# A change to a kernel

A Trainium2 kernel in raw Bass. Each change is traced through the code before it is run; then its result is given, and at the end why.

## The inputs

From the reference program:

~~~python
kernel_name = 'mk_flamingo_gated_d2_seqx_r2_d05e49'
~~~

The reference program's inputs, by name, type and shape:

~~~text
x: float32 [2, 2048, 512]
ctx_1024: float32 [2, 77, 512]
mask_BxS2_bf0: bool [2, 77]
g_xattn: float32 [2]
g_ffn: float32 [2]
L0_xattn_W: float32 [512, 512]
L0_xattn_b: float32 [512]
L0_ffn_w_up: float32 [2048, 512]
L0_ffn_w_down: float32 [512, 2048]
L1_xattn_Wq: float32 [512, 512]
L1_xattn_bq: float32 [512]
L1_xattn_Wkv: float32 [512, 1024]
L1_xattn_bkv: float32 [1024]
L1_xattn_Wout: float32 [512, 512]
L1_xattn_bout: float32 [512]
L1_ffn_gate_w: float32 [2048, 512]
L1_ffn_up_w: float32 [2048, 512]
L1_ffn_down_w: float32 [512, 2048]
L1_ffn_s_in: float32 [1]
L1_ffn_s_in_down: float32 [1]
~~~

## The kernel

This version passes the check below. Parts that the changes do not touch are left out, as marked.

~~~python
import numpy as np
import concourse.bass as bass
from concourse import mybir
from contextlib import ExitStack
F32, F16, BF16, F8 = mybir.dt.float32, mybir.dt.float16, mybir.dt.bfloat16, mybir.dt.float8e4
U8, U16, U32 = mybir.dt.uint8, mybir.dt.uint16, mybir.dt.uint32
ALU = mybir.AluOpType
ACT = mybir.ActivationFunctionType
AX = mybir.AxisListType
P = 128
B, S, D = 2, 2048, 512
M = 77
F = 2048
KD = D // P
KF = F // P
TILES = 4
T = TILES * P
GROUPS = B * S // T
HEADS, HD = 16, 32
HC = P // HD
NC = HEADS // HC
# ... lines 22 to 27 left out
FP4_PIECES = [(n, i) for n in range(3) for i in range(PIECES)]
QUANT_PARTS = 5
# ... lines 30 to 44 stand in the diff
TANH_UNITS = 4
# ... lines 46 to 59 left out
SLOT_Q = TILE_AT[-1] + 4
# ... lines 61 to 68 left out
PREP_SLOTS = SLOT_STATS1
# ... lines 70 to 82 stand in the diff
            return ctx.enter_context(nc.sbuf_tensor(name, shape, dt))
        w_up = sb("w_up", [P, KD, F], F8)
# ... lines 85 to 87 left out
        w_down = sb("w_down", [P, KF, D], BF16)
        w_q = [sb(f"w_q{i}", [P, KD, D], F16) for i in range(2)]
# ... lines 90 to 97 stand in the diff
        mrow = sb("mrow", [P, B, HC, M], BF16)
        borow = sb("borow", [P, D], F16)
        ident = sb("ident", [P, P], F32)
        ones = sb("ones", [P, 1], F32)
        powers = sb("powers", [P, 2, TILES], F32)
        def cols(name, n):
            return sb(name, [P, n], F32)
# ... lines 105 to 115 left out
        x3 = sb("x3", [P, TILES, D], F32)
        xt = [sb(f"xt{i}", [P, KD, T], F16) for i in range(2)]
        region = sb("region", [P, 2 * KF * T], F16)
        half = KF * T
        def f16_at(at, *dims):
            return region[:, at:at + dims[0] * dims[1]].rearrange("p (a b) -> p a b", a=dims[0])
        hn = [f16_at(i * 2 * F, 2, F) for i in range(2)]
        ht = [f16_at(half + i * 2 * F, 2, F).rearrange("p a (f t) -> p a f t", f=KF) for i in range(2)]
        stage_w = region[:, :].bitcast(F32)
# ... lines 125 to 145 stand in the diff
        stats = sb("stats", [P, 2, TILES, 6], F32)
        mv = sb("mv", [P, 2, TILES, 2], F32)
        ve, rstd = sb("ve", [P, 2, TILES], F32), sb("rstd", [P, 2, TILES], F32)
        rn, nm1, rs1, rr1 = (cols(n, TILES) for n in ("rn", "nm1", "rs1", "rr1"))
# ... lines 150 to 157 stand in the diff
        spare = pair[:, :, :].rearrange("p r f -> p (r f)").bitcast(F32)
        xqt = sb("xqt", [P, TILES, KD, P], BF16)
        hqt = sb("hqt", [P, KF, P], BF16)
        th = sb("th", [P, 2, D], F32)
# ... lines 162 to 179 left out
        spare_w = spare.rearrange("p (k d) -> p k d", k=KD)
# ... lines 181 to 194 stand in the diff
        sm = {n: ctx.enter_context(nc.semaphore("p_" + n)) for n in names}
        sg = {n: ctx.enter_context(nc.semaphore("g_" + n)) for n in per}
        def tile_at(n, lag):
            t, c = divmod(n - lag, NC)
            return t if c == NC - 1 and 0 <= t < TILES else None
# ... lines 200 to 206 stand in the diff
            eng.wait_ge(sg[name], g * per[name] + (per[name] if k is None else k) + ahead.get(name, 0))
        x_g_ap = x.rearrange("b (g t p) d -> g b p t d", t=TILES // B, p=P)
# ... lines 209 to 211 left out
        def _(sp):
            def load(dst, src, name):
                sp.dma_start(dst, src).then_inc(sm[name], 16)
# ... lines 215 to 233 left out
            sp.sem_inc(sg["stored"], ahead["stored"])
            load(wkv_s, chunks(wkv, KD), "loaded_kv")
            load(x3[0:M, 0:2, :], ctx_n, "loaded_kv")
# ... lines 237 to 242 stand in the diff
                load(stage_dn[i].rearrange("p (k d) -> p k d", k=KF // 2),
                     chunks(w_dn_t, KF)[:, i * KF // 2:(i + 1) * KF // 2, :], "loaded_dn")
            sp.wait_ge(sm["ctx_psum"], 3)
            load(stage_w.rearrange("p (k f) -> p k f", k=KD), chunks(w_up_t, KD), "loaded_up")
            load_x(0)
            sp.wait_ge(sm["split"], 1)
            for m, (n, i) in enumerate(FP4_PIECES):
                if m < 2:
                    sp.wait_ge(sm["ctx_done"], 2)
# ... lines 252 to 257 stand in the diff
                if n == 2:
                    sp.dma_start_transpose(w_down[:, :, i * P:(i + 1) * P], hq[:, :]).then_inc(sm["wt_done"], 16)
                else:
                    for t in range(TILES):
                        c = TILES * i + t
                        sp.dma_start_transpose((w_gate, w_gup)[n][:, :, c * P:(c + 1) * P],
                                               hq[:, t * D:(t + 1) * D]).then_inc(sm["wt_done"], 16)
# ... lines 265 to 271 left out
            for m, (n, i) in enumerate(FP4_PIECES):
                if m < 2:
                    sp.wait_ge(sm["wmax_part"], len(FP4_PIECES) - 1 + m)
                else:
                    sp.wait_ge(sm["piece_read"], m - 1)
# ... lines 277 to 279 left out
                if m in HT_AFTER:
# ... lines 281 to 286 stand in the diff
                    want(sp, "xqt", g, 16)
                sp.dma_start_transpose(xqt[:, 2 * h:2 * h + 2].rearrange("p t k c -> p (t k) c"),
                                       hq[:, 2 * h * D:2 * (h + 1) * D]).then_inc(sg["xqt"], 16)
# ... lines 290 to 299 left out
            def turns(g, g1):
# ... lines 301 to 306 left out
                if g1 is not None:
                    turn_ht(g1, 2)
                    turn_ht(g1, 3)
# ... lines 310 to 315 stand in the diff
                        turn_last(g, a)
            for g in range(GROUPS):
# ... lines 318 to 320 left out
        def _(pool):
# ... lines 322 to 329 left out
            eng.tensor_tensor(w_o[1][:, :, :], spare_w, w_o[0][:, :, :], ALU.subtract).then_inc(sm["wout_lo"], 1)
# ... lines 331 to 337 left out
            def root(stage, g):
                want(pool, f"var{stage}", g)
                eng.tensor_tensor(rstd[:, 0, :], ve[:, 0, :], powers[:, 0, :], ALU.pow).then_inc(sg[f"rstd{stage}"], 1)
            def root1(g, a):
                want(pool, "var1", g, a + 1)
                ts = slice(2 * a, 2 * a + 2)
                eng.tensor_tensor(rstd[:, 0, ts], ve[:, 0, ts], powers[:, 0, ts], ALU.pow).then_inc(sg["rstd1"], 1)
            def root4(g, a):
# ... lines 346 to 369 stand in the diff
                        ts = slice(2 * a, 2 * a + 2)
                        eng.tensor_tensor(rms[:, ts], ms[:, ts], powers[:, 1, ts], ALU.pow).then_inc(sg["rms"], 1)
# ... lines 372 to 386 left out
        def _(act):
# ... lines 388 to 405 left out
            def stage1(g, n):
                if (u := tile1_at(n, 1)) is not None:
                    x_hi(1, g, u)
                if (u := tile1_at(n, 3)) is not None:
                    want(act, "nm1", g, u + 1)
                    eng.activation(p1[:, u % 2, :], bank[u % 2][:, 0:M], ACT.Exp, bias=nm1[:, u:u + 1],
                                   accum_out=rs1[:, u:u + 1]).then_inc(sg["ex1"], 1)
                if (u := tile1_at(n, 4)) is not None:
                    want(act, "p1t", g, u + 1)
                    eng.activation(pt1[0][:, u % 2, :], bank[u % 2][0:M, P:2 * P], ACT.Copy).then_inc(sg["p1h"], 1)
# ... lines 416 to 418 left out
            def up(g, s):
                t, n = divmod(s, CHUNKS)
# ... lines 421 to 426 stand in the diff
                eng.activation(hn[0][:, t % 2, n * D:(n + 1) * D], bank[s % 2][:, :], ACT.Gelu).then_inc(sg["hh"], 1)
                want(act, "g32", g, s + 1)
                eng.activation(sq[:, :], g32[:, s % 2, :], ACT.Square,
                               accum_out=ssq[:, t, n:n + 1]).then_inc(sg["sq"], 1)
            def tanh4(g, u):
# ... lines 432 to 434 left out
                eng.activation(th[:, u % 2, :], bank[4][:, :], ACT.Tanh, scale=half_cg[:, :]).then_inc(sg["th"], 1)
            def silu4(g, u):
# ... lines 437 to 439 left out
                eng.activation(th[:, u % 2, :], bank[4][:, :], ACT.Silu, scale=cg[:, :]).then_inc(sg["th"], 1)
            def query(g, c):
# ... lines 442 to 472 stand in the diff
                        want(act, "out3", g, t)
                    eng.activation(ot[0], bank[3][:, :].rearrange("p (k t) -> p k t", k=KD),
                                   ACT.Copy).then_inc(sg["oth"], 1)
# ... lines 476 to 492 left out
            def phase_b(g, s4):
                for s in range(SLOTS):
# ... lines 495 to 500 left out
                    for t in T3_AT.get(s, ()):
# ... lines 502 to 511 stand in the diff
                phase_a(g, g + 1)
# ... lines 513 to 520 left out
        def _(dve):
            eng = nc.vector
            steps = [0]
            def done(ins):
                steps[0] += 1
                ins.then_inc(sm["dve_step"], 1)
            def settle():
                dve.wait_ge(sm["dve_step"], steps[0])
            def split(hi, lo, src):
# ... lines 530 to 539 stand in the diff
            for i in range(2):
                done(eng.tensor_copy(b0_two[:, :, i], b0[:, :]))
            dve.wait_ge(sm["ctx_psum"], 1)
# ... lines 543 to 548 left out
            for c in range(KD):
                src = bank[2 + c // 2][:, 256 * (c % 2):256 * (c % 2) + B * M].rearrange("p (b m) -> p b m", b=B)
# ... lines 551 to 555 left out
            done(eng.tensor_copy(crow[0:1], hi2[0:1]))
            dve.wait_ge(sm["loaded_q"], 16)
# ... lines 558 to 564 stand in the diff
                settle()
                split(vals0[0][:, b, :], vals0[1][:, b, :], sq[0:M, :])
# ... lines 567 to 570 left out
            for h in range(HC):
                done(eng.tensor_scalar(mrow[0:1, :, h, :], mask_b, -3e38, 10.0, ALU.mult, ALU.mult))
# ... lines 573 to 596 stand in the diff
                dve.wait_ge(sm[name], 16 * len(stages))
                dve.wait_ge(sm["wsum_all"], n)
# ... lines 599 to 799 left out
            def prepare(m, q):
# ... lines 801 to 807 left out
                if q == QUANT_PARTS - 1 and m:
# ... lines 809 to 845 stand in the diff
                        want(dve, "stored", g - 1)
                    eng.scalar_tensor_tensor(x3[:, t, :], bank[3][:, :], tg[:, 1:2], xb[:, t, :],
                                             ALU.mult, ALU.add).then_inc(sg["x3"], 1)
# ... lines 849 to 866 left out
            def phase_b(g, s4):
                if s4 is not None:
                    norm_stats(4, s4, (2, 3))
                for s in range(SLOTS):
# ... lines 871 to 889 left out
                    if SLOT_Q < s <= SLOT_Q + NC:
                        c = s - SLOT_Q - 1
                        want(dve, "qh", g, c + 1)
                        eng.tensor_tensor(qt[1][:, c, :], q32[:, c % 2, :], qt[0][:, c, :],
# ... lines 894 to 902 stand in the diff
                        for m, q in PREP_AT.get(s, []):
# ... lines 904 to 1002 left out
        def _(pe):
            mm, tr = nc.tensor.matmul, nc.tensor.transpose
            def product(out, pairs):
                for n, (lhs, rhs) in enumerate(pairs):
                    last = mm(out, lhs, rhs, start=(n == 0), stop=(n == len(pairs) - 1))
                return last
            pe.wait_ge(sm["loaded_w0t"], 2 * 16)
            for c in range(KD):
                cs = slice(c * P, (c + 1) * P)
                last = product(bank[6 + c // 2][:, 256 * (c % 2):256 * (c % 2) + B * M],
                               [(w0t_s[:, k, cs], ct[:, k, :]) for k in range(KD)])
            last.then_inc(sm["ctx_psum"], 1)
            pe.wait_ge(sm["loaded_w0"], 16)
            pe.wait_ge(sm["ctx_done"], 1)
            for c in range(KD):
                product(bank[2 + c // 2][:, 256 * (c % 2):256 * (c % 2) + B * M],
# ... lines 1019 to 1025 stand in the diff
            for b in range(B):
                last = product(bank[4 + b][0:M, :],
                               [(ct[:, k, b * M:(b + 1) * M], wkv_s[:, k, D:2 * D]) for k in range(KD)])
            last.then_inc(sm["ctx_psum"], 1)
# ... lines 1030 to 1039 stand in the diff
                elif stage == 3:
                    want(pe, "hh", g)
                for k in range(KD):
                    last = tr(state_bank(stage, t)[:, k * P:(k + 1) * P], xn[:, t, k * P:(k + 1) * P], ident[:, :])
                last.then_inc(sg[f"tr{stage}"], 1)
            def stage1(g, n):
# ... lines 1046 to 1054 left out
                if (u := tile1_at(n, 3)) is not None:
                    want(pe, "ex1", g, u + 1)
                    tr(bank[u % 2][0:M, P:2 * P], p1[:, u % 2, :], ident[:, :]).then_inc(sg["p1t"], 1)
                if (u := tile1_at(n, 5)) is not None:
                    b = u // 2
                    want(pe, "p1l", g, u + 1)
                    product(bank[u % 2][:, :], [(pt1[0][:, u % 2, :], vals0[0][:, b, :]),
                                                (pt1[0][:, u % 2, :], vals0[1][:, b, :]),
# ... lines 1063 to 1071 stand in the diff
                t, n = divmod(s, CHUNKS)
# ... lines 1073 to 1079 stand in the diff
                        want(pe, "xl2", g, t + 1)
                ts = slice(t * P, (t + 1) * P)
                for h in halves:
                    for k in range(h * KD // 2, (h + 1) * KD // 2):
                        for i in range(2):
                            last = mm(bank[s % 2][:, :], xt[i][:, k, ts], w_up[:, k, n * D:(n + 1) * D],
# ... lines 1086 to 1101 left out
            def gate_up(g, u):
                t, n = divmod(u, 4)
                ns = slice(n * D, (n + 1) * D)
                for i, (w, read) in enumerate(((w_gate, "hg"), (w_gup, "hid"))):
# ... lines 1106 to 1109 left out
                            want(pe, read, g, u)
# ... lines 1111 to 1123 stand in the diff
                if q == 0:
                    want(pe, "qh", g + 1)
                    want(pe, "hqt", g)
                for k in range(4 * q, 4 * q + 4):
                    last = mm(bank[3][:, :], hqt[:, k, :], w_down[:, k, :], start=(k == 0), stop=(k == KF - 1))
                if q == 3:
                    last.then_inc(sg["dn4"], 1)
            def query(g, c):
# ... lines 1132 to 1135 left out
                cs = slice(c * P, (c + 1) * P)
                product(bank[2 + c % 2][:, :],
                        [pr for k in range(KD) for pr in ((w_q[0][:, k, cs], xt[0][:, k, :]),
                                                          (w_q[0][:, k, cs], xt[1][:, k, :]),
                                                          (w_q[1][:, k, cs], xt[0][:, k, :]))]).then_inc(sg["qp"], 1)
# ... lines 1141 to 1187 stand in the diff
                        want(pe, "out4", g - 1)
# ... lines 1189 to 1195 stand in the diff
                            [pr for k in range(KD) for pr in ((ot[0][:, k, :], w_o[0][:, k, :]),
                                                              (ot[0][:, k, :], w_o[1][:, k, :]),
                                                              (ot[1][:, k, :], w_o[0][:, k, :]))]
                            + [(row_one[:, :], borow[:, :])]).then_inc(sg["out3"], 1)
# ... lines 1200 to 1207 left out
            def phase_b(g, s4):
                for s in range(SLOTS):
# ... lines 1210 to 1213 left out
                    for kind, k, halves in FILL_AT.get(s, ()):
                        if kind == "up":
                            up(g, k, halves)
                        else:
# ... lines 1218 to 1226 stand in the diff
                        query(g, s - SLOT_Q)
                    if s4 is not None and s in DOWN4_LAST:
# ... lines 1229 to 1234 stand in the diff
                phase_a(g, g + 1)
# ... lines 1236 to 1249 left out
def kernel(x, ctx_1024, mask_BxS2_bf0, g_xattn, g_ffn, L0_xattn_W, L0_xattn_b, L0_ffn_w_up, L0_ffn_w_down,
# ... lines 1251 to 1254 left out
    def rows(a, n):
# ... lines 1256 to 1258 left out
    ctx_1024 = np.asarray(ctx_1024)
# ... lines 1260 to 1266 stand in the diff
        w_up_t=np.asarray(L0_ffn_w_up).T, w_dn_t=np.asarray(L0_ffn_w_down).T,
        wq=L1_xattn_Wq, bq_c=by_chunk(np.asarray(L1_xattn_bq)),
# ... lines 1269 to 1275 stand in the diff
        ins[f"in_{name}"] = a
# ... lines 1277 to 1280 left out
~~~

## The check

Each version is built for the chip and then run in the instruction-level simulator with its race detector on. The run must end, and the outputs must be finite and agree with the reference within bounds. A version can fail by a data race, a semaphore race, a deadlock, NaN or inf, wrong values, a read of memory that it has not written, or a refusal by the build. The simulator fills memory that was never written with NaN and refuses most reads of bytes that still belong to an earlier tile.

## Change 1, to the kernel above

~~~diff
--- before.py
+++ after.py
@@ -30,15 +30,21 @@
 START1 = (0, 1, 6, 7)
 STATS1_AT = {2: (2,), 3: (3,)}
 NORM1_AT = 5
-LATE_QUANT, LATE_DOWN, LATE_OUT = 2, (4, 5, 6, 7), 8
+LATE_QUANT, LATE_DOWN, LATE_OUT = 0, (3, 4, 5, 6), 7
 VAR2_AT = START1[-1] + 7
 NORM2_AT = VAR2_AT + 2
 T2_AT = NORM2_AT + 1
 UPS_A = 8
-UP_AT = {T2_AT + 1 + i: i for i in range(UPS_A)}
-VAR4_AT = TILES * NC + 1
-X4_STEPS = {VAR4_AT + 2: (0, 1), VAR4_AT + 3: (2,), VAR4_AT + 4: (3,), VAR4_AT + 5: (4,)}
-STEPS = max(TILES * NC + 10, T2_AT + 1 + UPS_A)
+UP_AT = {T2_AT + 2 + i: i for i in range(UPS_A)}
+LAG_MX, LAG_S = 1, 5
+LAG_V = LAG_S + 2
+LAG_ON, LAG_OT, LAG_OTL, LAG_OUT, LAG_X3 = (LAG_V + i for i in (1, 2, 3, 4, 5))
+VAR4_AT = NC + NC - 1 + LAG_X3 + 1
+X4_STEPS = {VAR4_AT + 1: (0, 1), VAR4_AT + 2: (2,), VAR4_AT + 3: (3,), VAR4_AT + 4: (4,)}
+STEPS = TILES * NC + LAG_X3
+HE = HD + 1
+OA = HEADS // 2
+MXR = 48
 CHUNKS = F // D
 UP_SLOTS = TILES * CHUNKS
 TILE_AT = (1, 6, 11, 16)
@@ -70,13 +76,12 @@
 PREPS = [(m, q) for m in range(len(FP4_PIECES)) for q in range(2, QUANT_PARTS)]
 PREP_AT = {s: PREPS[len(PREPS) * s // PREP_SLOTS:len(PREPS) * (s + 1) // PREP_SLOTS] for s in range(PREP_SLOTS)}
 POOL_MS = {UPS_A + 5: 0, UP_SLOTS: 1}
-ROOT4_AFTER = UPS_A - 2
 HT_AFTER = {3: 0, 4: 1, 6: 2, 8: 3}
 WT_AT = [16 * (TILES * min(m, 2 * PIECES) + max(m - 2 * PIECES, 0)) for m in range(len(FP4_PIECES) + 1)]
 WT_DONE = WT_AT[-1]
 RADD = bass.bass_isa.ReduceOp.add
 RMAX = bass.bass_isa.ReduceOp.max
-def build(nc, x, ctx_t, ctx_n, mask, gates, s_in_r, w0, w0_t, b0_c, w_up_t, w_dn_t, wq, bq_c, wkv, bk_c,
+def build(nc, x, ctx_t, ctx_n, mask, gates, s_in_r, w0, w0_t, b0_c, w_up_t, w_dn_t, wq, bq_c, wkv, bk_c, mask_t,
           bv_r, wout, bout_r, gate_w, up_w, down_w, out):
     with ExitStack() as ctx:
         def sb(name, shape, dt):
@@ -90,8 +95,12 @@
         w_o = [sb(f"w_o{i}", [P, KD, D], F16) for i in range(2)]
         keys0 = [sb(f"keys0{i}", [P, KD, B, M], F16) for i in range(2)]
         vals0 = [sb(f"vals0{i}", [M, B, D], F16) for i in range(2)]
-        keys1 = [sb(f"keys1{i}", [P, B, NC, HC, M], F16) for i in range(2)]
-        vals1 = [sb(f"vals1{i}", [M, B, D], F16) for i in range(2)]
+        kst = sb("kst", [3 * HD, HEADS, B * M], F16)
+        vals1 = sb("vals1", [M, B, HEADS, HE], F16)
+        vals1_lo = sb("vals1_lo", [M, B, D], F16)
+        sel = sb("sel", [P, HEADS], BF16)
+        mx = sb("mx", [P, 2, P], BF16)
+        mask_u8, mcol = sb("mask_u8", [M, B], U8), sb("mcol", [M, B], F32)
         row_one = sb("row_one", [P, P], F16)
         crow = sb("crow", [P, B, M], F16)
         row_one_b = sb("row_one_b", [P, P], BF16)
@@ -125,21 +134,20 @@
         stage_dn = [w[:, :, :].rearrange("p k f -> p (k f)").bitcast(F32) for w in (w_gate, w_gup)]
         def f32_at(at, n):
             return region[:, at:at + 2 * n].bitcast(F32)
-        qt = [region[:, i * KD * T:(i + 1) * KD * T].rearrange("p (c t) -> p c t", c=NC) for i in range(2)]
-        q32 = f32_at(2 * KD * T, 2 * T).rearrange("p (r t) -> p r t", r=2)
-        at = 2 * KD * T + 4 * T
-        pt3 = [region[:, at + i * 2 * HC * P:at + (i + 1) * 2 * HC * P].rearrange("p (r h t) -> p r h t", r=2, h=HC)
+        qt = [region[:, i * 2 * F:i * 2 * F + F].rearrange("p (c t) -> p c t", c=NC) for i in range(2)]
+        p32 = f32_at(F, 2 * HC * P).rearrange("p (r n) -> p r n", r=2)
+        pt3 = [region[:, 3 * F + i * 2 * HC * P:3 * F + (i + 1) * 2 * HC * P].rearrange("p (r n) -> p r n", r=2)
                for i in range(2)]
         xn = f32_at(half, TILES * D).rearrange("p (t d) -> p t d", t=TILES)
-        at = half + 2 * TILES * D
-        p3 = f32_at(at, 2 * HC * M).rearrange("p (r h m) -> p r h m", r=2, h=HC)
-        at += 4 * HC * M
+        on3 = f32_at(2 * half - 4 * D, D)
         ot = [region[:, 2 * half - (2 - i) * D:2 * half - (1 - i) * D].rearrange("p (k t) -> p k t", k=KD)
               for i in range(2)]
-        assert at <= 2 * half - 2 * D
+        qs = sb("qs", [3 * HD, HEADS, T], F16)
         g32 = sb("g32", [P, 2, T], F32)
-        sq, acc = sb("sq", [P, T], F32), sb("acc", [P, T], F32)
-        on3 = acc[:, :]
+        q32 = g32
+        k_stage = [g32[:, :, :].rearrange("p a d -> p (a d)").bitcast(F16)[:, i * NC * B * M:(i + 1) * NC * B * M]
+                   .rearrange("p (c n) -> p c n", c=NC) for i in range(2)]
+        sq = sb("sq", [P, T], F32)
         p1 = sq[:, 0:2 * M].rearrange("p (t m) -> p t m", t=2)
         pt1 = [sq[0:M, 2 * M + i * P:2 * M + (i + 1) * P].bitcast(F16).rearrange("p (r t) -> p r t", r=2)
                for i in range(2)]
@@ -150,8 +158,8 @@
         ms, rms, rr2 = (cols(n, TILES) for n in ("ms", "rms", "rr2"))
         ssq = sb("ssq", [P, TILES, CHUNKS], F32)
         ve2, sdev = sb("ve2", [P, 2, TILES], F32), sb("sdev", [P, 2, TILES], F32)
-        nm3 = sb("nm3", [P, 2, HC], F32)
-        rs3, rr3 = sb("rs3", [P, 2, HEADS], F32), cols("rr3", HEADS)
+        nm3 = sb("nm3", [P, 2, MXR], F32)
+        rr3 = cols("rr3", HEADS)
         hid = sb("hid", [P, F], F32)
         pair = sb("pair", [P, 2, F], F16)
         code_all, hq = pair[:, 0, :], pair[:, 1, :].bitcast(BF16)
@@ -181,14 +189,14 @@
         hid_w = hid[:, :].rearrange("p (k d) -> p k d", k=KD)
         bank = [ctx.enter_context(nc.psum_tensor(f"bank{i}", [P, D], F32)) for i in range(8)]
         names = ("pool_step pool_const dve_step loaded_small loaded_w0 loaded_w0t loaded_b0 loaded_kv loaded_q "
-                 "loaded_o loaded_up loaded_dn loaded_piece0 loaded_piece1 split wout_hi wout_lo ctx_psum ctx_done tern_part tern_done wsum_all "
+                 "loaded_o loaded_up loaded_dn loaded_piece0 loaded_piece1 split wout_hi wout_lo ctx_psum ctx_done stacked_k tern_part tern_done wsum_all "
                  "wmax_part wmax_all piece_read piece_codes wt_done last_turn0 last_turn1 tanh_done").split()
         per = dict(xin=32, var1=2, var2=1, var3=1, var4=2, rstd1=2, rstd2=1, rstd3=1, rstd4=2,
                    xn1=4, xn2=4, xn3=4, tr1=4, tr2=4, tr3=4, xh1=4, xh2=4, xh3=4, xl1=4, xl2=4, xl3=4,
                    sc1=4, nm1=4, ex1=4, p1t=4, p1h=4, p1l=4, o1=4, x1=4,
                    up=16, g32=16, hh=16, hl=16, sq=16, ms=2, rms=2, ht_even=64, ht_odd=64, dn=4, x2=4,
-                   qp=4, q32=4, qh=4, ql=4, sc3=16, nm3=16, p3=16, p3t=16, p3h=16,
-                   p3l=16, o3=16, on3=4, ott=4, oth=4, otl=4, out3=4, x3=4,
+                   qp=4, q32=4, qh=4, ql=4, stacked0=192, stacked1=192, sc3=16, nm3=16, nmc=4, nmt=4, mh=4, ml=4,
+                   s3=16, p3=16, p3l=16, o3=16, on3=8, ott=4, oth=4, otl=4, out3=4, x3=4,
                    xq=2, xqt=32, gu=16, th=16, gate=16, hg=TANH_UNITS, hid=16, hq=4, hqt=64, dn4=4,
                    out4=4, stored=32)
         ahead = dict(stored=per["stored"])
@@ -200,7 +208,8 @@
         def tile1_at(n, lag):
             return START1.index(n - lag) if n - lag in START1 else None
         def state_bank(stage, t):
-            return bank[t % 2 + (4 if stage == 2 and t >= 2 else 0)]
+            return bank[t % 2]
+        o_parts = (bank[2][:, 0:OA * HE], bank[5][:, 0:OA * HE])
         def want_ht(eng, g, t):
             want(eng, ("ht_even", "ht_odd")[t % 2], g, 32 * (t // 2 + 1))
         def want(eng, name, g, k=None):
@@ -237,6 +246,7 @@
             load(x3[0:M, 2, :], bv_r, "loaded_kv")
             load(x3[0:2, 3, :], bout_r, "loaded_kv")
             load(mask_b, mask, "loaded_kv")
+            load(mask_u8[:, :], mask_t, "loaded_kv")
             load(hid_w, chunks(wq, KD), "loaded_q")
             load(spare.rearrange("p (k d) -> p k d", k=KD), chunks(wout, KD), "loaded_o")
             for i in range(2):
@@ -252,6 +262,11 @@
                 else:
                     sp.wait_ge(sm["wmax_part"], m - 1)
                 load_piece(piece_in[m % 2], n, i, m)
+                if m == 1:
+                    for r in range(3):
+                        for j in range(HC):
+                            sp.dma_start(kst[HD * r:HD * (r + 1), :, :].rearrange("p (c j) n -> p c j n", j=HC)[:, :, j, :],
+                                         k_stage[r % 2][HD * j:HD * (j + 1)]).then_inc(sm["stacked_k"], 16)
             def turn(m):
                 n, i = FP4_PIECES[m]
                 sp.wait_ge(sm["piece_codes"], m + 1)
@@ -281,6 +296,17 @@
                     turn_ht(0, HT_AFTER[m])
             for m in (-2, -1):
                 turn(len(FP4_PIECES) + m)
+            def stack_q(g):
+                want_ht(sp, g, 2)
+                want_ht(sp, g, 3)
+                for a in range(2):
+                    cs = slice(2 * a, 2 * a + 2)
+                    for r, made, i in ((0, "qh", 0), (1, "qh", 0), (2, "ql", 1)):
+                        want(sp, made, g, 2 * a + 2)
+                        for j in range(HC):
+                            dst = qs[HD * r:HD * (r + 1), :, :].rearrange("p (c j) t -> p c j t", j=HC)[:, cs, j, :]
+                            sp.dma_start(dst, qt[i][HD * j:HD * (j + 1), cs, :]).then_inc(sg[f"stacked{a}"], 16)
+            stack_q(0)
             def turn_x(g, h):
                 want(sp, "xq", g, h + 1)
                 if h:
@@ -310,6 +336,7 @@
                 turn_h(g, 1)
                 turn_h(g, 2)
                 if g1 is not None:
+                    stack_q(g1)
                     turn_h(g, 3)
                 else:
                     for a in range(2):
@@ -346,24 +373,36 @@
                 want(pool, "var4", g, a + 1)
                 eng.tensor_tensor(rstd[:, 1, 2 * a:2 * a + 2], ve[:, 1, 2 * a:2 * a + 2], powers[:, 0, 0:2],
                                   ALU.pow).then_inc(sg["rstd4"], 1)
+            def low3(g, m):
+                want(pool, "p3", g, m + 1)
+                eng.tensor_tensor(pt3[1][0:M, m % 2, :], p32[0:M, m % 2, :], pt3[0][0:M, m % 2, :],
+                                  ALU.subtract).then_inc(sg["p3l"], 1)
+            def low(g, s):
+                t, n = divmod(s, CHUNKS)
+                ns = slice(n * D, (n + 1) * D)
+                want(pool, "hh", g, s + 1)
+                if t >= 2 and n == 0:
+                    want_ht(pool, g, t - 2)
+                eng.tensor_tensor(hn[1][:, t % 2, ns], g32[:, s % 2, :], hn[0][:, t % 2, ns],
+                                  ALU.subtract).then_inc(sg["hl"], 1)
             def phase_a(g3, g1):
-                if g1 is not None:
-                    root1(g1, 1)
-                    want(pool, "var2", g1)
-                    eng.tensor_tensor(sdev[:, :, :], ve2[:, :, :], powers[:, :, :], ALU.pow).then_inc(sg["rstd2"], 1)
-                if g3 is not None:
-                    root4(g3, 0)
+                for n in range(STEPS):
+                    if g1 is not None and n == max(STATS1_AT):
+                        root1(g1, 1)
+                    if g1 is not None and n == VAR2_AT:
+                        want(pool, "var2", g1)
+                        eng.tensor_tensor(sdev[:, :, :], ve2[:, :, :], powers[:, :, :], ALU.pow).then_inc(sg["rstd2"], 1)
+                    if g3 is not None and 0 <= n - LAG_S < TILES * NC:
+                        low3(g3, n - LAG_S)
+                    if g3 is not None and n == VAR4_AT:
+                        root4(g3, 0)
+                    if g1 is not None and n in UP_AT:
+                        low(g1, UP_AT[n])
             def phase_b(g, s4):
-                for s in range(UP_SLOTS):
-                    t, n = divmod(s, CHUNKS)
-                    ns = slice(n * D, (n + 1) * D)
-                    want(pool, "hh", g, s + 1)
-                    if t >= 2 and n == 0:
-                        want_ht(pool, g, t - 2)
-                    eng.tensor_tensor(hn[1][:, t % 2, ns], g32[:, s % 2, :], hn[0][:, t % 2, ns],
-                                      ALU.subtract).then_inc(sg["hl"], 1)
-                    if s4 is not None and s == ROOT4_AFTER:
-                        root4(s4, 1)
+                if s4 is not None:
+                    root4(s4, 1)
+                for s in range(UPS_A, UP_SLOTS):
+                    low(g, s)
                     if s + 1 in POOL_MS:
                         a = POOL_MS[s + 1]
                         want(pool, "ms", g, a + 1)
@@ -421,6 +460,8 @@
                 want(act, "up", g, s + 1)
                 if s >= 2:
                     want(act, "hl", g, s - 1)
+                elif g:
+                    want(act, "ql", g - 1)
                 eng.activation(g32[:, s % 2, :], bank[s % 2][:, :], ACT.Gelu).then_inc(sg["g32"], 1)
                 if t >= 2 and n == 0:
                     want_ht(act, g, t - 2)
@@ -442,31 +483,31 @@
                 want(act, "qp", g, c + 1)
                 if c >= 2:
                     want(act, "ql", g, c - 1)
+                else:
+                    want(act, "hl", g)
                 eng.activation(q32[:, c % 2, :], bank[2 + c % 2][:, :], ACT.Identity,
                                bias=bq[:, c:c + 1]).then_inc(sg["q32"], 1)
                 eng.activation(qt[0][:, c, :], bank[2 + c % 2][:, :], ACT.Identity,
                                bias=bq[:, c:c + 1]).then_inc(sg["qh"], 1)
-            def powers_of(g, n):
-                want(act, "nm3", g, n + 1)
-                if n >= 2:
-                    want(act, "p3t", g, n - 1)
-                t, c = divmod(n, NC)
-                for j in range(HC):
-                    h = HC * c + j
-                    last = eng.activation(p3[:, n % 2, j, :], bank[4 + n % 2][:, j * M:(j + 1) * M], ACT.Exp,
-                                          bias=nm3[:, n % 2, j:j + 1], accum_out=rs3[:, t % 2, h:h + 1])
-                last.then_inc(sg["p3"], 1)
+            def powers_of(g, m):
+                b = m // NC // 2
+                want(act, "s3", g, m + 1)
+                if m >= 2:
+                    want(act, "p3l", g, m - 1)
+                eng.activation(p32[0:M, m % 2, :], bank[6 + m % 2][0:M, :], ACT.Exp, bias=mcol[:, b:b + 1])
+                if m >= 2:
+                    want(act, "o3", g, m - 1)
+                eng.activation(pt3[0][0:M, m % 2, :], bank[6 + m % 2][0:M, :], ACT.Exp,
+                               bias=mcol[:, b:b + 1]).then_inc(sg["p3"], 1)
             def attend(g, n):
-                if 2 <= n <= TILES * NC + 1:
-                    m = n - 2
-                    want(act, "p3t", g, m + 1)
-                    if m >= 2:
-                        want(act, "o3", g, m - 1)
-                    eng.activation(pt3[0][0:M, m % 2], bank[6 + m % 2][0:M, :].rearrange("p (h t) -> p h t", h=HC),
-                                   ACT.Copy).then_inc(sg["p3h"], 1)
-                if 0 < n < TILES * NC:
-                    powers_of(g, n)
-                t = tile_at(n, 6)
+                t = tile_at(n, LAG_MX)
+                if t is not None:
+                    want(act, "nmt", g, t + 1)
+                    eng.activation(mx[0:MXR, t % 2, :], bank[5][0:MXR, 0:P],
+                                   ACT.Copy).then_inc(sg["mh"], 1)
+                if 0 <= n - LAG_S < TILES * NC:
+                    powers_of(g, n - LAG_S)
+                t = tile_at(n, LAG_OT)
                 if t is not None:
                     want(act, "ott", g, t + 1)
                     if t:
@@ -502,10 +543,9 @@
                         x_hi(3, g, t)
                     if s == SLOT_STORE0 and s4 is not None:
                         store(s4, 0)
-                    if s == SLOT_Q + NC - 1:
-                        powers_of(g, 0)
                     if SLOT_Q <= s < SLOT_Q + NC:
                         query(g, s - SLOT_Q)
+            act.wait_ge(sm["stacked_k"], 3 * HC * 16)
             phase_a(None, 0)
             phase_b(0, None)
             for g in range(GROUPS - 1):
@@ -530,10 +570,14 @@
                 done(eng.tensor_copy(hi, src))
                 settle()
                 done(eng.tensor_tensor(lo, src, hi, ALU.subtract))
-            for a in (row_one, crow, borow, keys1[0], keys1[1], mrow, row_one_b):
+            for a in (row_one, crow, borow, mrow, row_one_b, sel, mx, nm3):
                 done(eng.memset(a[:], 0.0))
             done(eng.memset(ones[:, :], 1.0))
+            done(eng.memset(vals1[:], 1.0))
             settle()
+            dve.wait_ge(sm["pool_const"], 1)
+            for at in (0, HD):
+                done(eng.tensor_copy(sel[at:at + HEADS, :], ident[at:at + HEADS, at:at + HEADS]))
             done(eng.memset(row_one[0:2, :], 1.0))
             done(eng.memset(row_one_b[0:1, :], 1.0))
             dve.wait_ge(sm["loaded_b0"], 16)
@@ -558,7 +602,8 @@
             done(eng.tensor_copy(w_q[0][:, :, :], hid_w))
             settle()
             eng.tensor_tensor(w_q[1][:, :, :], hid_w, w_q[0][:, :, :], ALU.subtract).then_inc(sm["split"], 1)
-            dve.wait_ge(sm["loaded_kv"], 5 * 16)
+            dve.wait_ge(sm["loaded_kv"], 6 * 16)
+            done(eng.tensor_scalar(mcol[:, :], mask_u8[:, :], -3e38, None, ALU.mult))
             dve.wait_ge(sm["tanh_done"], 1)
             for b in range(B):
                 done(eng.tensor_scalar(sq[0:M, :], x3[0:M, b, :], tg[0:M, 0:1], None, ALU.mult))
@@ -573,24 +618,19 @@
             settle()
             dve.wait_ge(sm["ctx_psum"], 3)
             dve.wait_ge(sm["loaded_small"], 4 * 16)
-            kt = acc[:, 0:B * M]
+            kt = th[:, 1, 0:B * M]
+            k_hi, k_lo = k_stage
             for c in range(NC):
                 done(eng.tensor_scalar(kt, bank[c // 2][:, 256 * (c % 2):256 * (c % 2) + B * M], bk[:, c:c + 1], HD ** -0.5,
                                        ALU.add, ALU.mult))
                 settle()
-                for i in range(2):
-                    for j in range(HC):
-                        rows = slice(HD * j, HD * (j + 1))
-                        src = kt[rows].rearrange("p (b m) -> p b m", b=B)
-                        if i == 0:
-                            done(eng.tensor_copy(keys1[0][rows, :, c, j, :], src))
-                        else:
-                            done(eng.tensor_tensor(keys1[1][rows, :, c, j, :], src, keys1[0][rows, :, c, j, :], ALU.subtract))
-                    settle()
+                split(k_stage[0][:, c, :], k_stage[1][:, c, :], kt)
+                settle()
             for b in range(B):
                 done(eng.tensor_tensor(sq[0:M, :], bank[4 + b][0:M, :], x3[0:M, 2, :], ALU.add))
                 settle()
-                split(vals1[0][:, b, :], vals1[1][:, b, :], sq[0:M, :])
+                heads = sq[0:M, :].rearrange("p (h e) -> p h e", h=HEADS)
+                split(vals1[:, b, :, 0:HD], vals1_lo[:, b, :].rearrange("p (h e) -> p h e", h=HEADS), heads)
                 settle()
             eng.memset(th[0:1, 0, 0:1], 0.0).then_inc(sm["ctx_done"], 1)
             for n, i, w, name, stages in ((1, 1, w_dn, "loaded_dn", stage_dn), (2, 0, w_up, "loaded_up", [stage_w])):
@@ -809,37 +849,42 @@
                     dve.wait_ge(sm["wt_done"], WT_AT[m])
                 quantise(piece_in[m % 2], None, None, [q], sm["piece_codes"], m)
             def row_max(g, n):
+                t, c = divmod(n, NC)
                 want(dve, "sc3", g, n + 1)
-                eng.tensor_reduce(nm3[:, n % 2, :], bank[4 + n % 2][:, 0:HC * M].rearrange("p (h m) -> p h m", h=HC),
+                if t >= 2 and c == 0:
+                    want(dve, "nmt", g, t - 1)
+                eng.tensor_reduce(nm3[:, t % 2, HC * c:HC * (c + 1)], bank[4][:, 0:HC * M].rearrange("p (h m) -> p h m", h=HC),
                                   AX.X, ALU.max, negate=True).then_inc(sg["nm3"], 1)
             def attend(g, n):
-                t = tile_at(n, 5)
+                m = n - LAG_ON
+                if m % 2 == 1 and 0 <= m < TILES * NC:
+                    t, a = divmod(m // 2, 2)
+                    hs = slice(OA * a, OA * (a + 1))
+                    want(dve, "o3", g, m + 1)
+                    if t and a == 0:
+                        want(dve, "ott", g, t)
+                    src = o_parts[a].rearrange("p (h e) -> p h e", e=HE)
+                    done(eng.reciprocal(rr3[:, hs], src[:, :, HD]))
+                    settle()
+                    eng.tensor_tensor(on3.rearrange("p (h e) -> p h e", h=HEADS)[:, hs], src[:, :, 0:HD],
+                                      rr3[:, hs].unsqueeze(2).to_broadcast([P, OA, HD]), ALU.mult).then_inc(sg["on3"], 1)
+                if n < TILES * NC:
+                    row_max(g, n)
+                t = tile_at(n, 0)
                 if t is not None:
-                    want(dve, "o3", g, NC * t + NC)
-                    if t:
-                        want(dve, "ott", g, t)
-                    eng.tensor_tensor(on3[:, :].rearrange("p (h e) -> p h e", h=HEADS),
-                                      bank[2][:, :].rearrange("p (h e) -> p h e", h=HEADS),
-                                      rr3[:, :].unsqueeze(2).to_broadcast([P, HEADS, HD]),
-                                      ALU.mult).then_inc(sg["on3"], 1)
-                if 2 <= n < TILES * NC:
-                    row_max(g, n)
-                if 3 <= n <= TILES * NC + 2:
-                    m = n - 3
-                    want(dve, "p3h", g, m + 1)
-                    eng.tensor_tensor(pt3[1][0:M, m % 2], bank[6 + m % 2][0:M, :].rearrange("p (h t) -> p h t", h=HC),
-                                      pt3[0][0:M, m % 2], ALU.subtract).then_inc(sg["p3l"], 1)
-                t = tile_at(n, 3)
+                    want(dve, "nm3", g, NC * (t + 1))
+                    eng.tensor_copy(nm3[:, t % 2, HD:HD + HEADS], nm3[:, t % 2, 0:HEADS]).then_inc(sg["nmc"], 1)
+                t = tile_at(n, LAG_MX)
                 if t is not None:
-                    want(dve, "p3", g, NC * t + NC)
-                    done(eng.reciprocal(rr3[:, :], rs3[:, t % 2, :]))
-                    settle()
-                t = tile_at(n, 7)
+                    want(dve, "mh", g, t + 1)
+                    eng.tensor_tensor(mx[HD:HD + HEADS, t % 2, :], bank[5][HD:HD + HEADS, 0:P],
+                                      mx[HD:HD + HEADS, t % 2, :], ALU.subtract).then_inc(sg["ml"], 1)
+                t = tile_at(n, LAG_OTL)
                 if t is not None:
                     want(dve, "oth", g, t + 1)
                     eng.tensor_tensor(ot[1], bank[3][:, :].rearrange("p (k t) -> p k t", k=KD), ot[0],
                                       ALU.subtract).then_inc(sg["otl"], 1)
-                t = tile_at(n, 9)
+                t = tile_at(n, LAG_X3)
                 if t is not None:
                     want(dve, "out3", g, t + 1)
                     if t == 0:
@@ -894,9 +939,6 @@
                                           ALU.subtract).then_inc(sg["ql"], 1)
                     if s == SLOT_NORM1 and g + 1 < GROUPS:
                         norm(1, g + 1, xin, (0, 1))
-                    if s == SLOT_Q + NC - 1:
-                        row_max(g, 0)
-                        row_max(g, 1)
                     if s4 is None:
                         if s in SLOT_MS:
                             mean_square(g, SLOT_MS[s])
@@ -1019,7 +1061,7 @@
                         [(w0_s[:, k, c * P:(c + 1) * P], et[:, k, :]) for k in range(KD)])
             product(bank[6][0:2, 0:B * M],
                     [(b0_two[:, k, :], et[:, k, :]) for k in range(KD)]).then_inc(sm["ctx_psum"], 1)
-            pe.wait_ge(sm["loaded_kv"], 5 * 16)
+            pe.wait_ge(sm["loaded_kv"], 6 * 16)
             for c in range(NC):
                 product(bank[c // 2][:, 256 * (c % 2):256 * (c % 2) + B * M],
                         [(wkv_s[:, k, c * P:(c + 1) * P], ct[:, k, :]) for k in range(KD)])
@@ -1030,10 +1072,7 @@
             pe.wait_ge(sm["tern_done"], 3)
             def x_t(stage, g, t):
                 want(pe, f"xn{stage}", g, t + 1)
-                if t >= 2 and stage == 2:
-                    if g:
-                        want(pe, "p3", g - 1)
-                elif t >= 2:
+                if t >= 2:
                     want(pe, *(("x1", g, t - 1) if stage == 1 else (f"xl{stage}", g, t - 1)))
                 elif stage == 2:
                     want(pe, "x1", g, t + 3)
@@ -1063,9 +1102,8 @@
                                                 (pt1[1][:, u % 2, :], vals0[0][:, b, :])]).then_inc(sg["o1"], 1)
                 if (u := tile1_at(n, 0)) is not None:
                     x_t(1, g, u)
-                if n == T2_AT:
-                    for t in range(TILES):
-                        x_t(2, g, t)
+                for t in {T2_AT: (0, 1), T2_AT + 1: (2, 3)}.get(n, ()):
+                    x_t(2, g, t)
                 if n in UP_AT:
                     up(g, UP_AT[n])
             def up(g, s, halves=(0, 1)):
@@ -1073,7 +1111,7 @@
                 if 0 not in halves:
                     pass
                 elif s < 2:
-                    want(pe, "xl2", g, s + 1)
+                    want(pe, "xl2", g, s + 3)
                 else:
                     want(pe, "hh", g, s - 1)
                     if n == 0 and t >= 2:
@@ -1111,13 +1149,11 @@
                     if n == 0 and t % 2 == 0 and i == 0:
                         want(pe, "xqt", g, 16 * (t // 2 + 1))
                     if u == 0 and i == 0:
-                        want(pe, "p3", g)
-                        if g + 1 < GROUPS:
-                            want(pe, "xl2", g + 1)
+                        want(pe, "on3", g)
                     last = product(bank[4 + i][:, :], [(xqt[:, t, k, :], w[:, k, ns]) for k in range(KD)])
                     last.then_inc(sg["gate" if i == 0 else "gu"], 1)
             def down4(g, t):
-                want(pe, *(("out4", g, t) if t else ("p3l", g)))
+                want(pe, *(("out4", g, t) if t else ("p3", g)))
                 want(pe, "hqt", g, 16 * (t + 1))
                 product(bank[7][:, :], [(hqt[:, k, :], w_down[:, k, :]) for k in range(KF)]).then_inc(sg["dn4"], 1)
             def late_down(g, q):
@@ -1141,47 +1177,66 @@
             def scores(g, n):
                 t, c = divmod(n, NC)
                 b = t // 2
-                if t == 0:
-                    want(pe, "ql", g, c + 1)
+                if t == 0 and c % 2 == 0:
+                    want(pe, f"stacked{c // 2}", g)
                 if n == 0 and g:
                     want(pe, "hid", g - 1)
-                if n >= 2:
-                    want(pe, "p3", g, n - 1)
-                sl = slice(t * P, (t + 1) * P)
-                k_hi, k_lo = (a[:, b, c].rearrange("p h m -> p (h m)") for a in keys1)
-                product(bank[4 + n % 2][:, 0:HC * M],
-                        [(qt[0][:, c, sl], k_hi), (qt[0][:, c, sl], k_lo), (qt[1][:, c, sl], k_hi),
-                         (row_one_b[:, :], mrow[:, b].rearrange("p h m -> p (h m)"))]).then_inc(sg["sc3"], 1)
+                if n:
+                    want(pe, "nm3", g, n)
+                at = bank[4]
+                mm(at[:, 0:HC * M], row_one_b[:, :], mrow[:, b].rearrange("p h m -> p (h m)"), start=True, stop=False)
+                for j in range(HC):
+                    last = mm(at[:, j * M:(j + 1) * M], qs[:, HC * c + j, t * P:(t + 1) * P],
+                              kst[:, HC * c + j, b * M:(b + 1) * M], start=False, stop=(j == HC - 1))
+                last.then_inc(sg["sc3"], 1)
+            def turn_max(g, t):
+                want(pe, "nmc", g, t + 1)
+                if t >= 2:
+                    want(pe, "on3", g, 2 * (t - 1))
+                tr(bank[5][0:MXR, 0:P], nm3[:, t % 2, :], ident[:, :]).then_inc(sg["nmt"], 1)
+            def shifted_scores(g, m):
+                t, c = divmod(m, NC)
+                b = t // 2
+                if c == 0:
+                    want(pe, "ml", g, t + 1)
+                if m >= 2:
+                    want(pe, "p3", g, m - 1)
+                elif m == 1 and g:
+                    want(pe, "out4", g - 1, TILES - 1)
+                for j in range(HC):
+                    h = HC * c + j
+                    last = product(bank[6 + m % 2][0:M, j * P:(j + 1) * P],
+                                   [(kst[:, h, b * M:(b + 1) * M], qs[:, h, t * P:(t + 1) * P]),
+                                    (sel[0:MXR, h:h + 1].to_broadcast([MXR, M]), mx[0:MXR, t % 2, :])])
+                last.then_inc(sg["s3"], 1)
+            def weigh(g, m):
+                t, c = divmod(m, NC)
+                b = t // 2
+                want(pe, "p3l", g, m + 1)
+                if c % 2 == 0 and t:
+                    want(pe, "on3", g, 2 * t - 1 + c // 2)
+                part = o_parts[c // 2]
+                for j in range(HC):
+                    h = HC * c + j
+                    at = HE * (h % OA)
+                    p_hi, p_lo = (a[0:M, m % 2, j * P:(j + 1) * P] for a in pt3)
+                    mm(part[:, at:at + HE], p_hi, vals1[:, b, h, :], start=True, stop=False)
+                    mm(part[:, at:at + HD], p_hi, vals1_lo[:, b, h * HD:(h + 1) * HD], start=False, stop=False)
+                    last = mm(part[:, at:at + HE], p_lo, vals1[:, b, h, :], start=False, stop=True)
+                last.then_inc(sg["o3"], 1)
             def attend(g, n):
-                if 2 <= n < TILES * NC:
+                t = tile_at(n, LAG_MX)
+                if t is not None:
+                    turn_max(g, t)
+                if n < TILES * NC:
                     scores(g, n)
-                if 4 <= n <= TILES * NC + 3:
-                    m = n - 4
-                    t, c = divmod(m, NC)
-                    b = t // 2
-                    want(pe, "p3l", g, m + 1)
-                    if c == 0 and t:
-                        want(pe, "on3", g, t)
-                    for j in range(HC):
-                        h = HC * c + j
-                        es = slice(h * HD, (h + 1) * HD)
-                        last = product(bank[2][:, es], [(pt3[0][0:M, m % 2, j, :], vals1[0][:, b, es]),
-                                                        (pt3[0][0:M, m % 2, j, :], vals1[1][:, b, es]),
-                                                        (pt3[1][0:M, m % 2, j, :], vals1[0][:, b, es])])
-                    last.then_inc(sg["o3"], 1)
-                if 2 <= n <= TILES * NC + 1:
-                    m = n - 2
-                    want(pe, "p3", g, m + 1)
-                    if m >= 2:
-                        want(pe, "p3l", g, m - 1)
-                    elif m == 1 and g:
-                        want(pe, "out4", g - 1, TILES - 1)
-                    for j in range(HC):
-                        last = tr(bank[6 + m % 2][0:M, j * P:(j + 1) * P], p3[:, m % 2, j, :], ident[:, :])
-                    last.then_inc(sg["p3t"], 1)
-                t = tile_at(n, 6)
+                if 0 <= n - LAG_S < TILES * NC:
+                    shifted_scores(g, n - LAG_S)
+                if 0 <= n - LAG_V < TILES * NC:
+                    weigh(g, n - LAG_V)
+                t = tile_at(n, LAG_OT)
                 if t is not None:
-                    want(pe, "on3", g, t + 1)
+                    want(pe, "on3", g, 2 * t + 2)
                     if t:
                         want(pe, "x3", g, t)
                     elif g:
@@ -1189,7 +1244,7 @@
                     for k in range(KD):
                         last = tr(bank[3][:, k * P:(k + 1) * P], on3[:, k * P:(k + 1) * P], ident[:, :])
                     last.then_inc(sg["ott"], 1)
-                t = tile_at(n, 8)
+                t = tile_at(n, LAG_OUT)
                 if t is not None:
                     want(pe, "otl", g, t + 1)
                     product(bank[3][:, :],
@@ -1218,9 +1273,6 @@
                             down(g, *divmod(k, 4), s4 is None, halves)
                     for t in T3_AT.get(s, ()):
                         x_t(3, g, t)
-                    if s == SLOT_Q + NC - 1:
-                        scores(g, 0)
-                        scores(g, 1)
                     if SLOT_Q <= s < SLOT_Q + NC:
                         if s == SLOT_Q:
                             want(pe, "xl3", g)
@@ -1229,6 +1281,7 @@
                         down4(s4, DOWN4_LAST[s])
             phase_a(None, 0)
             phase_b(0, None)
+            pe.wait_ge(sm["stacked_k"], 3 * HC * 16)
             pe.wait_ge(sm["piece_codes"], len(FP4_PIECES))
             pe.wait_ge(sm["wt_done"], WT_DONE)
             for g in range(GROUPS - 1):
@@ -1260,7 +1313,7 @@
     bkv = np.asarray(L1_xattn_bkv)
     arrays = dict(
         x=x, ctx_t=ctx_1024.transpose(2, 0, 1), ctx_n=ctx_1024.transpose(1, 0, 2),
-        mask=np.asarray(mask_BxS2_bf0)[None],
+        mask=np.asarray(mask_BxS2_bf0)[None], mask_t=np.asarray(mask_BxS2_bf0).T,
         gates=rows(np.concatenate([np.asarray(g_xattn), np.asarray(g_ffn)]), P),
         s_in_r=rows(np.concatenate([np.asarray(L1_ffn_s_in), np.asarray(L1_ffn_s_in_down)]), P),
         w0=L0_xattn_W, w0_t=np.asarray(L0_xattn_W).T, b0_c=by_chunk(np.asarray(L0_xattn_b)),
@@ -1269,7 +1322,7 @@
         wkv=L1_xattn_Wkv, bk_c=by_chunk(bkv[:D]), bv_r=rows(bkv[D:], M),
         wout=L1_xattn_Wout, bout_r=rows(np.asarray(L1_xattn_bout), 2),
         gate_w=L1_ffn_gate_w, up_w=L1_ffn_up_w, down_w=L1_ffn_down_w)
-    nc = bacc.Bacc("TRN2", target_bir_lowering=False, num_devices=1)
+    nc = bacc.Bacc("TRN2", target_bir_lowering=False, num_devices=1, dynamic_dma_scratch_size=1024)
     ins, args = {}, {}
     for name, a in arrays.items():
         a = np.ascontiguousarray(a)
~~~

### Trace

1. Hunks in order.
   - Constants: late work moves to 0, 3-6 and 7. `UP_AT` becomes steps 19..26. Lags are MX 1, S 5, V 7, ON 8, OT 9, OTL 10, OUT 11, X3 12. `VAR4_AT`=20, `STEPS`=28.
   - Signature: `mask_t` added.
   - SBUF: `keys1` and `acc` go. `kst`, `qs`, `sel`, `mx`, `mcol`, `vals1` with 33 columns per head and `vals1_lo` arrive. `qt` and `pt3` move within `region`, and `p32` and `on3` are placed there; `q32` and `k_stage` alias `g32`.
   - Semaphores: `stacked_k`, `stacked0/1`, `nmc`, `nmt`, `mh`, `ml`, `s3` added; `on3` is 8 per group.
   - Banks: stage 2 uses 0/1; outputs use 2 and 5; maxima are transposed into 5; scores use 4; shifted scores use 6/7.
   - SP: a sixth kv load and the stacking DMAs.
   - Pool: takes `low3`, and `low` moves partly into phase A.
   - ACT, DVE, PE: new attention; DMA scratch set to 1024.

2. Key stacking. `k_stage` needs 2*4*154 = 1232 fp16 of the 2048 in `g32`. Its DMAs follow `ctx_done` >= 2 at m=1, and that increment comes after the last `settle()`. There are 3*4 DMAs, 192 counts, matching `3 * HC * 16`. Could ACT overwrite `g32` first? `act.wait_ge(sm["stacked_k"], ...)` precedes `phase_a(None, 0)`. The Trainium skill's DMA page says only the full count means the data landed, and both waiters ask for all of it. Closed.

3. Algebra. `kst` rows are hi, lo, hi and `qs` rows are hi, hi, lo, so K=96 gives hi·hi + lo·hi + hi·lo, the three old products. `sel` has identities at rows 0..15 and 32..47. `mx` holds hi at 0..15, zeros at 16..31 because `nm3` is cleared, and the residue at 32..47. The product adds -max for head h. `mcol` is 0 or -3e38, so masked keys give exp 0. `vals1` is memset to 1.0, and column 32 then returns the sum of p_hi + p_lo. The values match.

4. kv count: wkv, ctx_n, bv_r, bout_r, mask_b, mask_u8 = 6, and both waits say 6*16. `mcol` is written before `ctx_done`; ACT sees it through `stacked_k`. `sel`, `mx`, `nm3` and `vals1` reach PE the same way. `sel` is copied from `ident` after `pool_const` >= 1; Pool's line is left out.

5. Query stacking. Per half a there are 3*4 DMAs, 192 counts = `per`. Each waits `qh` or `ql` up to 2a+2. Could `qs` still be read by group g-1? The new query matmul is queued behind g-1's phase A on PE, and `qh` follows it. Could `hn` overwrite `qt` first? `qt[0]` is elements 0..2047 and `qt[1]` 4096..6143, the even slots. Those are rewritten at `up` 0, step 19; PE waited `stacked0` and `stacked1` at n=0 and n=2, and ACT waits `up`, Pool `hh`. Closed.

6. `p32` (2048..4095) and `pt3` (6144..8191) share the odd `hn` slots. The last `low3` is n=20 and the last `weigh` n=22; odd writes start at `up` 4, n=23. ACT needs `up` 5 and `hl` 3. Pool's `low` 2 at n=21 comes after `low3(15)`, and PE's `weigh(15)` precedes `up` 4. Closed.

7. `on3` is 14336..15359 and `ot` 15360..16383, inside `ht[1]` odd slot (14336..16383). `turn_ht(g1, 1)` needs tile 1, whose last chunk is `up` 7 at n=26. PE's last `ot` read is n=15+11=26, the same step. Does the read come first? The last `on3` transpose is n=24. If `attend` precedes `stage1` in PE's `phase_a`, the read precedes `up` 7 and the transfer is ordered through `hh`. That loop is left out. Pool's visible order, `low3` before `low`, agrees with attention first. It stays the thinnest margin.

8. Bank 5. `turn_max(t)` runs at n=4t+4. Part 1 of tile t-1 is first written at n=4t+5. PE at n=4t+5 runs `shifted_scores(4t)` first, which waits `ml` t+1, so ACT's and DVE's reads are over before `weigh(4t-2)`. The next `turn_max(t+1)` waits `on3` >= 2t, covering both halves through tile t-1. At t=0 and 1 no part-1 data exists: `weigh(2)` is n=9, after `turn_max(1)` at n=8. For the group boundary, `scores(g,0)` waits `hid` of g-1, and gate work waits all of `on3`. Closed, so no bank conflict.

9. Bank 2 and `weigh`. Tile 1 c=0 waits `on3` 1, c=2 waits 2, tile 3 c=2 waits 6: the half being overwritten has been read each time. Each head's `start=True` clears the bank's bits, not its data (PSUM page of the Trainium skill), and every head closes before the next. In bank 4 the mask matmul starts all 308 columns and the heads accumulate on it.

10. Buffer reuse in attention. ACT at m waits `s3` m+1, `p3l` m-1 and `o3` m-1, so `weigh(m-2)` has finished with `pt3`. PE at `shifted_scores(m)` waits `p3` m-1. At n=m+5 PE issues `shifted_scores(m)` and then `weigh(m-2)`, which needs `low3(m-2)` and, where its c is even and its t >= 1, an earlier `on3`. No cycle at m=2, 8 or 15. `nm3`: for t>=2, c=0 waits `nmt` t-1. `mx` tile t follows PE's `shifted_scores(4t-5)` at n=4t in program order. `on3` of tile t waits `ott` t (DVE n=4t+9, PE n=4t+8). Closed.

11. Stage 2 in two steps: tiles 2 and 3 wait `xl2` 1 and 2, and `up` 0/1 wait `xl2` 3/4. Would ACT or DVE, possibly handling all four at n=17, block PE's n=18? PE needs `p3` 12, `p3l` 12 and `otl` 2. The first two come from n=16. `otl` 2 is DVE n=17, available if DVE attends before its stage work; that order is also left out. Consistent attention-first order closes it.

12. Pool. `root4(g3,0)` at n=20 needs `x3` of tiles 0 and 1, at DVE n=15 and 19. `low` 0 at n=19 waits `hh` 1, and ACT produces it without later Pool work. `g32` as `q32`: the first queries wait all 16 `hl`; `up` 0/1 of the next group wait `ql`. Closed.

13. Space. Added: qs 16384, kst 4928, vals1 2112, vals1_lo 2048, mx 512, nm3 384, small ones 42 = 26410. Removed: keys1 9856, vals1 4096, acc 2048, 160 of nm3/rs3. Net +10250 bytes per partition. The scratch argument of 1024, against the 16 KiB carveout the Trainium skill gives, would free 15360. The full total cannot be formed.

14. Legality. GpSimd touches only SBUF, in `low3` `p32`/`pt3`. DVE's `ml` takes one PSUM input, starting at partition 32. DMA sides keep partitions in dim 0 and a contiguous last dim.

15. No printed line shows a fault. The riskiest access is the `ot` read against `turn_ht(g1, 1)`, closed by attention-first issue on PE and the `up`-`hh` chain. The bank 5 sharing is closed by `want(pe, "ml", g, t + 1)`. The forecast is a pass, with residual risk in the left-out loop orders and space.

Verdict before the run: it passes the check (chance of passing: 73 in 100).

### Result

The version passed the check. It also gave the right result on a Trainium2 chip.

## Why change 1 passed

A near version failed with a data race:

~~~text
PsumBankConflict: PSUM bank conflict (core 0): Activation READ(bank4) and the earlier PE WRITE(bank4) both use PSUM bank 4, partitions 0-31, and nothing orders them: the earlier instruction is PE instruction #541 and engine Activation is only synchronized with PE instructions through #536.
Prior Instruction I-9138 :  PE Matmult out=[dt.float32@bank4_set+231:[[512, 128], [1, 77]]] in=[dt.float16@kst_set+462:[[2464, 96], [1, 77]], dt.float16@qs_set+1664:[[8192, 96], [1, 128]]] start_tensor_calc=False stop_tensor_calc=True tile_size=(128, 128) tile_position=(0, 0)  update:S[g_sc3]++1
[cut]
~~~

From that version to this one (the hunks that bear on the fault; 4 others are left out):

~~~diff
--- before.py
+++ after.py
@@ -210,6 +210,5 @@
         def state_bank(stage, t):
             return bank[t % 2]
-        def o_parts(t):
-            return ((0, OA, bank[2][:, 0:OA * HE]), (OA, HEADS, bank[4 + t % 2][:, OB_AT:OB_AT + (HEADS - OA) * HE]))
+        o_parts = (bank[2][:, 0:OA * HE], bank[5][:, 0:OA * HE])
         def want_ht(eng, g, t):
             want(eng, ("ht_even", "ht_odd")[t % 2], g, 32 * (t // 2 + 1))
@@ -505,5 +504,5 @@
                 if t is not None:
                     want(act, "nmt", g, t + 1)
-                    eng.activation(mx[0:MXR, t % 2, :], bank[4 + t % 2][0:MXR, OB_AT:OB_AT + P],
+                    eng.activation(mx[0:MXR, t % 2, :], bank[5][0:MXR, 0:P],
                                    ACT.Copy).then_inc(sg["mh"], 1)
                 if 0 <= n - LAG_S < TILES * NC:
@@ -855,21 +854,19 @@
                 if t >= 2 and c == 0:
                     want(dve, "nmt", g, t - 1)
-                eng.tensor_reduce(nm3[:, t % 2, HC * c:HC * (c + 1)], bank[4 + n % 2][:, 0:HC * M].rearrange("p (h m) -> p h m", h=HC),
+                eng.tensor_reduce(nm3[:, t % 2, HC * c:HC * (c + 1)], bank[4][:, 0:HC * M].rearrange("p (h m) -> p h m", h=HC),
                                   AX.X, ALU.max, negate=True).then_inc(sg["nm3"], 1)
             def attend(g, n):
-                t = tile_at(n, LAG_ON)
-                if t is not None:
-                    want(dve, "o3", g, NC * t + NC)
-                    if t:
+                m = n - LAG_ON
+                if m % 2 == 1 and 0 <= m < TILES * NC:
+                    t, a = divmod(m // 2, 2)
+                    hs = slice(OA * a, OA * (a + 1))
+                    want(dve, "o3", g, m + 1)
+                    if t and a == 0:
                         want(dve, "ott", g, t)
-                    parts = [(slice(h0, h1), src.rearrange("p (h e) -> p h e", e=HE)) for h0, h1, src in o_parts(t)]
-                    for hs, src in parts:
-                        done(eng.reciprocal(rr3[:, hs], src[:, :, HD]))
+                    src = o_parts[a].rearrange("p (h e) -> p h e", e=HE)
+                    done(eng.reciprocal(rr3[:, hs], src[:, :, HD]))
                     settle()
-                    for hs, src in parts:
-                        last = eng.tensor_tensor(on3.rearrange("p (h e) -> p h e", h=HEADS)[:, hs], src[:, :, 0:HD],
-                                                 rr3[:, hs].unsqueeze(2).to_broadcast([P, hs.stop - hs.start, HD]),
-                                                 ALU.mult)
-                    last.then_inc(sg["on3"], 1)
+                    eng.tensor_tensor(on3.rearrange("p (h e) -> p h e", h=HEADS)[:, hs], src[:, :, 0:HD],
+                                      rr3[:, hs].unsqueeze(2).to_broadcast([P, OA, HD]), ALU.mult).then_inc(sg["on3"], 1)
                 if n < TILES * NC:
                     row_max(g, n)
@@ -881,5 +878,5 @@
                 if t is not None:
                     want(dve, "mh", g, t + 1)
-                    eng.tensor_tensor(mx[HD:HD + HEADS, t % 2, :], bank[4 + t % 2][HD:HD + HEADS, OB_AT:OB_AT + P],
+                    eng.tensor_tensor(mx[HD:HD + HEADS, t % 2, :], bank[5][HD:HD + HEADS, 0:P],
                                       mx[HD:HD + HEADS, t % 2, :], ALU.subtract).then_inc(sg["ml"], 1)
                 t = tile_at(n, LAG_OTL)
@@ -1185,7 +1182,7 @@
                 if n == 0 and g:
                     want(pe, "hid", g - 1)
-                if n >= 2:
-                    want(pe, "nm3", g, n - 1)
-                at = bank[4 + n % 2]
+                if n:
+                    want(pe, "nm3", g, n)
+                at = bank[4]
                 mm(at[:, 0:HC * M], row_one_b[:, :], mrow[:, b].rearrange("p h m -> p (h m)"), start=True, stop=False)
                 for j in range(HC):
@@ -1196,6 +1193,6 @@
                 want(pe, "nmc", g, t + 1)
                 if t >= 2:
-                    want(pe, "on3", g, t - 1)
-                tr(bank[4 + t % 2][0:MXR, OB_AT:OB_AT + P], nm3[:, t % 2, :], ident[:, :]).then_inc(sg["nmt"], 1)
+                    want(pe, "on3", g, 2 * (t - 1))
+                tr(bank[5][0:MXR, 0:P], nm3[:, t % 2, :], ident[:, :]).then_inc(sg["nmt"], 1)
             def shifted_scores(g, m):
                 t, c = divmod(m, NC)
~~~

The easiest break is a PSUM bank conflict in the new attention. The near version put the transposed maxima of tile t in `bank[4 + t % 2]` beside the scores in `bank[4 + n % 2]`.

Its message decodes exactly:
- Output offset 231 = 3*77 is the fourth head of a chunk.
- `kst` offset 462 = 3*154 is head 3, batch 0.
- `qs` offset 1664 = 3*512 + 128 is tile 1.

The write is therefore `scores` at n=4. Before it in that step PE issues `turn_max` of tile 0, one mask matmul and three head matmuls, which fits the gap from #536 to #541. ACT's read is likely the `mx` copy of tile 0, which waits only for `nmt`.

Here scores use only `bank[4]`, and `want(pe, "nm3", g, n)` makes each rewrite wait for DVE's reduction. The maxima sit at `bank[5][0:MXR, 0:P]`. PE's next write to bank 5 is `weigh(4t-2)` for t >= 1, queued behind `shifted_scores(4t)`, whose `want(pe, "ml", g, t + 1)` follows both ACT's and DVE's reads. `turn_max` then waits `on3` at 2*(t-1), so both output halves through tile t-2 have been read.

The rule is in the message and in the PSUM page of the Trainium skill: two engines may not touch one bank and quadrant unordered, even at different columns.

The trace in hindsight. Step 8 decided it. It traces bank 5 with the right numbers: `turn_max(t)` at n=4t+4, `weigh(4t-2)` at n=4t+5, the `ml` wait between them, and `on3` at 2t before the next transpose. 

One gap remains: step 9 checks bank 4's accumulation but never quotes `want(pe, "nm3", g, n)`, the line that orders PE's rewrite after DVE's read. Step 15 ranks the `ot` read above the bank sharing that failed in the near version.

Steps 7 and 11 rested on left-out loop orders, step 4 on a left-out Pool line, and step 13 on a total that could not be formed. The result shows that the build fits and that no race or deadlock was reported; it does not print those lines.

To carry over. When a change packs different PSUM results into one bank, list every engine's access to that bank per loop step, disjoint columns included, and find the wait that orders each foreign read against TensorE's next write there.
